# A change to a kernel

A Trainium2 kernel in raw Bass. Each change is traced through the code before it is run; then its result is given, and at the end why.

## The inputs

From the reference program:

~~~python
kernel_name = 'mk_gnn_preln_d2_gnn_r8_2edf58'
~~~

The reference program's inputs, by name, type and shape:

~~~text
x: float32 [12500, 32]
src: int32 [400000]
dst: int32 [400000]
edge_attr_3: float32 [400000, 3]
edge_weight: float32 [400000]
L0_gnn_Wq: float32 [32, 32]
L0_gnn_Wk: float32 [32, 32]
L0_gnn_Wv: float32 [32, 32]
L0_gnn_Wo: float32 [32, 32]
L1_gnn_w1: float32 [1, 64]
L1_gnn_b1: float32 [64]
L1_gnn_w2: float32 [64, 384]
L1_gnn_b2: float32 [384]
~~~

## The kernel

This version passes the check below. Parts that the changes do not touch are left out, as marked.

~~~python
from contextlib import ExitStack
from math import pi, sqrt
import concourse.bass as bass
from concourse import mybir
FP32 = mybir.dt.float32
BF16 = mybir.dt.bfloat16
FP16 = mybir.dt.float16
I32 = mybir.dt.int32
U32 = mybir.dt.uint32
ALU = mybir.AluOpType
ACT = mybir.ActivationFunctionType
AX = mybir.AxisListType
P = 128
# ... lines 14 to 17 left out
GROUP = 4
# ... lines 19 to 21 left out
T = 54
SLOTS = 3132
CHUNKS = SLOTS // T
PAIRS = CHUNKS // 2
EDGES_PAD = P * SLOTS
# ... lines 27 to 38 left out
BURST = 9
ROWW = 128
SP_, SC_ = 116, 27
BB = BLOCKS + 1
# ... lines 43 to 47 left out
SUMS = HEADS * HC
# ... lines 49 to 60 left out
assert CHUNKS * T == SLOTS and 2 * PAIRS == CHUNKS and GPC * TRI == T and SP_ * SC_ * ROWW == EDGES_PAD
# ... lines 62 to 85 left out
def power_of_two(v, step, x):
    step(v.tensor_scalar(x, x, 1.0e-12, None, ALU.max))
    step(v.tensor_scalar(x.bitcast(I32), x.bitcast(I32), 0x7F800000, None, ALU.bitwise_and))
# ... lines 89 to 92 left out
def normalise(nc, vec, step, squares, x, h, mean, var, root_asked, root_done, asked):
    step(nc.vector.tensor_reduce(mean[:, :], x, axis=AX.X, op=ALU.add))
# ... lines 95 to 97 left out
    step(nc.vector.tensor_reduce(var[:, :], squares, axis=AX.X, op=ALU.add))
# ... lines 99 to 104 left out
def prologue(nc, a, k):
    with ExitStack() as ctx:
        sb = lambda name, shape, dt=FP32: ctx.enter_context(nc.sbuf_tensor(name, shape, dt))
        pb = lambda name, shape, dt=FP32: ctx.enter_context(nc.psum_tensor(name, shape, dt))
        sem = lambda name: ctx.enter_context(nc.semaphore(name))
# ... lines 110 to 112 left out
        zeros = sb("zeros", [P, SLOTS])
# ... lines 114 to 119 left out
        samp_i, samp = sb("samp_i", [SP_, SC_], I32), sb("samp", [SP_, SC_])
        starts_i, starts = sb("starts_i", [SP_, P + 1], I32), sb("starts", [SP_, P + 1])
        lows_i, lows = sb("lows_i", [SP_, BB], I32), sb("lows", [SP_, BB])
# ... lines 123 to 127 left out
        nid_i, nid = sb("nid_i", [P, BB], I32), sb("nid", [P, BB])
        row, row_i = sb("row", [P, BB]), sb("row_i", [P, BB], I32)
        drow = sb("drow", [P, BB, ROWW], I32)
# ... lines 131 to 133 left out
        first_at, first_i = sb("first_at", [P, BLOCKS]), sb("first_i", [P, BLOCKS], I32)
        last_at = sb("last_at", [P, BLOCKS])
        pair = sb("pair", [P, BLOCKS, 2])
        mine_i, mine = sb("mine_i", [P, 1], I32), sb("mine", [P, 1])
        edge_i, last_dst, prev_dst = sb("edge_i", [P, 1], I32), sb("last_dst", [P, 1], I32), sb("prev_dst", [P, 1], I32)
# ... lines 139 to 156 left out
        with nc.Block() as block:
            @block.sync
            def _(sp):
# ... lines 160 to 165 left out
                dst = a["dst"].rearrange("(p s) -> p s", s=SLOTS)
                with nc.allow_non_contiguous_dma(reason="one word per partition"):
                    sp.dma_start(mine_i[:, :], dst[:, 0:1]).then_inc(ends_loaded, 16)
                    sp.dma_start(last_dst[:, :], dst[:, SLOTS - 1:SLOTS]).then_inc(ends_loaded, 16)
                    sp.dma_start(prev_dst[:, :], a["dst_ext"][0:EDGES_PAD].rearrange("(p s) -> p s", s=SLOTS)[:, 0:1]).then_inc(ends_loaded, 16)
# ... lines 171 to 179 left out
            def _(pool):
# ... lines 181 to 184 left out
                nc.gpsimd.iota(edge_i[:, :], pattern=[[0, 1]], base=0, channel_multiplier=SLOTS).then_inc(consts_ready, 1)
# ... lines 186 to 190 left out
                for b in range(BB):
                    nc.gpsimd.indirect_dma_start(
                        drow[:, b, :], None, a["dst_rows"],
                        bass.IndirectOffsetOnAxis(ap=row_i[:, b:b + 1].bitcast(U32), axis=0),
# ... lines 195 to 197 left out
                for b in range(BLOCKS):
                    if b == BLOCKS - 10:
# ... lines 200 to 202 left out
                        mine_at = bass.IndirectOffsetOnAxis(ap=mine_i[:, :].bitcast(U32), axis=0)
# ... lines 204 to 207 left out
                    nc.gpsimd.indirect_dma_start(
                        a["qexp"], bass.IndirectOffsetOnAxis(ap=first_i[:, b:b + 1].bitcast(U32), axis=0),
# ... lines 210 to 213 left out
            def _(act):
                step = chain(act, act_done)
                act.wait_ge(pool_done, 1)
                rows = a["qexp"][0:EDGES_PAD, :].rearrange("(p s) c -> p (s c)", s=SLOTS)
                for j in range(D):
                    act.dma_start(rows[:, j * SLOTS:(j + 1) * SLOTS], zeros[:, :]).then_inc(q_filled, 16)
                act.wait_ge(root_asked, 1)
                nc.scalar.activation(var[:, :], var[:, :], ACT.Sqrt).then_inc(root_done, 1)
                with act.Fori(0, TURNS) as i:
# ... lines 223 to 227 left out
                    nc.scalar.activation(
                        q[:, bass.ds(i * (BATCH * GROUP), BATCH * GROUP), :].rearrange("p (g j) c -> p g j c", j=GROUP),
# ... lines 230 to 232 left out
            def _(pe):
                pe.wait_ge(onehots, 1)
                for s in range(SC_):
                    nc.tensor.matmul(psC[:, 0:BB], above[:, s, 0:P], ones[:, :], start=(s == 0), stop=False)
                    last = nc.tensor.matmul(psC[:, 0:BB], here[:, s, :], less[:, s, :], start=False, stop=(s == SC_ - 1))
                last.then_inc(counted, 1)
                pe.wait_ge(w_loaded, 16 * GROUP * 3)
                pe.wait_ge(pool_done, 4)
                with pe.Fori(0, TURNS) as i:
                    pe.wait_ge(staged, i + 1)
                    for g in range(BATCH):
                        last = nc.tensor.transpose(psT[:, (g * P) // 512, (g * P) % 512:(g * P) % 512 + P],
                                                   stage[:, g, :], ident[:, :])
                    last.then_inc(turned, 1)
                    pe.wait_ge(hT_ready, i + 1)
                    for g in range(BATCH):
                        last = nc.tensor.matmul(psM[:, g, 0:GROUP * 3 * D], hT[:, g, :],
                                                wqkv[:, :, :].rearrange("p j c -> p (j c)"), start=True, stop=True)
                    last.then_inc(projected, 1)
            @block.vector
            def _(vec):
# ... lines 254 to 263 left out
                step(v.tensor_reduce(part[:, :], above[:, :, :], axis=AX.X, op=ALU.add))
# ... lines 265 to 276 left out
                with vec.Fori(0, TURNS) as i:
                    v.tensor_copy(stage[:, :, :].rearrange("p g n -> p (g n)"),
                                  hs[:, bass.ds(i * (BATCH * GROUP), BATCH * GROUP), :].rearrange("p b c -> p (b c)")
                                  ).then_inc(staged, 1)
                    vec.wait_ge(q_out, i + 1)
                    v.tensor_copy(
                        kv[:, bass.ds(i * (BATCH * GROUP), BATCH * GROUP), :].rearrange("p (g j) c -> p g j c", j=GROUP),
# ... lines 284 to 286 left out
                for g in range(PARTS):
# ... lines 288 to 290 left out
                    step(v.tensor_reduce(ptr[:, at], below[:, :, :], axis=AX.X, op=ALU.add))
                    step(v.scalar_tensor_tensor(out=ptr[:, at], in0=row[:, at], scalar=float(ROWW), in1=ptr[:, at], op0=ALU.mult, op1=ALU.add))
                    part_lo, part_hi = max(0, g * PART - 1), (g + 1) * PART - 1
                    lo, hi, at = ptr[:, part_lo:part_hi], ptr[:, part_lo + 1:part_hi + 1], slice(part_lo, part_hi)
                    step(v.tensor_tensor(some[:, at], hi, lo, ALU.is_gt))
                    step(v.tensor_scalar(first_at[:, at], some[:, at], -FAR, FAR, ALU.mult, ALU.add))
                    step(v.tensor_tensor(first_at[:, at], first_at[:, at], lo, ALU.add))
                    step(v.tensor_copy(first_i[:, at], first_at[:, at]))
                    vec.sem_inc(first_asked, 1)
                lo, hi = ptr[:, 0:BLOCKS], ptr[:, 1:BB]
                step(v.tensor_scalar(last_at[:, :], hi, -1.0 - EDGES_PAD, None, ALU.add))
                step(v.tensor_tensor(last_at[:, :], last_at[:, :], some[:, :], ALU.mult))
                step(v.tensor_scalar(last_at[:, :], last_at[:, :], float(EDGES_PAD), None, ALU.add))
                step(v.tensor_copy(k["last_i"][:, :], last_at[:, :]))
                step(v.tensor_copy(pair[:, :, 0], lo))
                step(v.tensor_copy(pair[:, :, 1], hi))
                vec.sem_inc(table_asked, 1)
                vec.wait_ge(ends_loaded, 48)
                step(v.tensor_tensor(k["whole"][:, :], last_dst[:, :], prev_dst[:, :], ALU.is_equal))
                vec.wait_ge(own_here, 16)
                step(v.tensor_copy(mine[:, :], edge_i[:, :]))
                step(v.tensor_scalar(cross[:, 2:3], own[:, 1:2], -1.0, None, ALU.add))
                step(v.tensor_copy(k["end_i"][:, :], cross[:, 2:3]))
                step(v.tensor_tensor(cross[:, 0:1], own[:, 0:1], mine[:, :], ALU.is_lt))
                step(v.tensor_scalar(mine[:, :], mine[:, :], float(SLOTS), None, ALU.add))
                step(v.tensor_tensor(cross[:, 1:2], cross[:, 2:3], mine[:, :], ALU.is_lt))
                step(v.tensor_tensor(cross[:, 0:1], cross[:, 0:1], cross[:, 1:2], ALU.mult))
                step(v.tensor_scalar(cross[:, 0:1], cross[:, 0:1], -FAR, FAR, ALU.mult, ALU.add))
                step(v.tensor_tensor(cross[:, 0:1], cross[:, 0:1], cross[:, 2:3], ALU.add))
                step(v.tensor_copy(k["patch_i"][:, :], cross[:, 0:1]))
def attention(nc, a, k):
    with ExitStack() as ctx:
        sb = lambda name, shape, dt=FP32: ctx.enter_context(nc.sbuf_tensor(name, shape, dt))
        sem = lambda name: ctx.enter_context(nc.semaphore(name))
        T1 = T + 1
        src_i = [sb(f"src_i{b}", [P, T], I32) for b in range(2)]
        kv = [sb(f"kv{b}", [P, T, 2 * D]) for b in range(2)]
        dst_i = [sb(f"dst_i{b}", [P, T1], I32) for b in range(2)]
        attr = [sb(f"attr{b}", [P, T, 3]) for b in range(2)]
        qin = [sb(f"qin{b}", [P, T, D]) for b in range(2)]
        same = sb("same", [P, T1])
        pen = sb("pen", [P, T1])
        pen_c = sb("pen_c", [P, HEADS, T1])
        qseed = sb("qseed", [P, D, T1])
        psQ, psD = (ctx.enter_context(nc.psum_tensor(n, [P, 2048], FP32)) for n in ("psQ", "psD"))
        qrun = psQ[:, 0:D * T1].rearrange("p (c t) -> p c t", t=T1)
        weight = psQ[:, WEIGHT_AT:WEIGHT_AT + HEADS * T].rearrange("p (h t) -> p h t", t=T)
        decay_c = psD[:, 0:SUMS * T1].rearrange("p (c t) -> p c t", t=T1)
        qk = sb("qk", [P, HEADS, T, DH])
        score = sb("score", [P, HEADS, T1])
        decay = sb("decay", [P, HEADS, T1])
        rel = sb("rel", [P, HEADS, T])
        ev, sums = sb("ev", [P, HEADS, HC, T1]), k["sums"]
        peak = k["peak"]
        out = [sb(f"out{b}", [P, T, STATE]) for b in range(2)]
        sq, rn = sb("sq", [P, T, 3]), sb("rn", [P, T])
        frame = [sb(f"frame_out{b}", [P, T, 9]) for b in range(2)]
        sgn, inv, xy = sb("sgn", [P, T]), sb("inv", [P, T]), sb("xy", [P, T])
        zrow = sb("zrow", [2, STATE])
        w1, b1, scale = sb("w1", [P, 1]), sb("b1", [P, 1]), sb("scale", [P, 1])
        w_all, tops, scale0, ones_row = sb("w_all", [P, SLOTS]), sb("tops", [P, 3]), sb("scale0", [1, 1]), sb("ones_row", [1, P])
        w_row = [sb(f"w_row{q}", [P, PIECE]) for q in range(2)]
        high = [sb(f"high{q}", [P, PIECE], FP16) for q in range(2)]
        low = [sb(f"low{q}", [P, PIECE], FP16) for q in range(2)]
        units = psD[:, 0:PIECE]
        src_loaded, dst_loaded, attr_loaded, q_loaded, kv_here, stored = (
            [sem(f"{n}{b}") for b in range(2)] for n in ("src_loaded", "dst_loaded", "attr_loaded", "q_loaded", "kv_here", "stored"))
        kv_free, dst_free, attr_free, q_free = (sem(n) for n in ("kv_free", "dst_free", "attr_free", "q_free"))
        flags_ready, spread_ready, q_scanned, exps_asked, exps_ready = (sem(n) for n in (
            "flags_ready", "spread_ready", "q_scanned", "exps_asked", "exps_ready"))
        sums_ready, sums_copied, rn_asked, rn_ready = (sem(n) for n in ("sums_ready", "sums_copied", "rn_asked", "rn_ready"))
        frame_ready, frame_free = sem("frame_ready"), sem("frame_free")
        w_here, hid_stored = ([sem(f"{n}{q}") for q in range(2)] for n in ("w_here", "hid_stored"))
        w_loaded, scale_steps, scale_back = (sem(n) for n in ("w_loaded2", "scale_steps", "scale_back"))
        units_ready, high_ready, split_done = sem("units_ready"), sem("high_ready"), sem("split_done")
        frame_stored = [sem(f"frame_stored{b}") for b in range(2)]
        vec_done, zrow_set, chunk_begun = sem("vec_done2"), sem("zrow_set"), sem("chunk_begun")
        edges = lambda name: a[name].rearrange("(p s) -> p s", s=SLOTS)
        with nc.Block() as block:
            @block.sync
            def _(sp):
                base = a["dst_ext"]
                before = base[0:EDGES_PAD].rearrange("(p s) -> p s", s=SLOTS)
                def load_src(b, at):
                    sp.dma_start(src_i[b][:, :], edges("src")[:, bass.ds(at, T)]).then_inc(src_loaded[b], 16)
                def load_w(q, chunk):
                    for h in range(2):
                        sp.dma_start(w_row[q][h * HID:(h + 1) * HID, :],
                                     a["wT"][bass.ds(chunk * (T * P) + (2 * q + h) * PIECE, PIECE)].rearrange("(o n) -> o n", o=1).to_broadcast([HID, PIECE])
                                     ).then_inc(w_here[q], 16)
                def store_units(q, chunk):
                    for h in range(2):
                        frm, to = slice(h * HID, (h + 1) * HID), slice((2 * q + h) * PIECE, (2 * q + h + 1) * PIECE)
                        sp.dma_start(a["hid"][bass.ds(chunk * P, HID), to], high[q][frm, :]).then_inc(hid_stored[q], 16)
                        sp.dma_start(a["hid"][bass.ds(chunk * P + HID, HID), to], low[q][frm, :]).then_inc(hid_stored[q], 16)
                load_src(0, 0)
                load_src(1, T)
                sp.dma_start(w_all[:, :], a["wT"].rearrange("(p s) -> p s", s=SLOTS)).then_inc(w_loaded, 16)
                for half in (slice(0, HID), slice(HID, P)):
                    sp.dma_start(w1[half, :], a["w1"]).then_inc(w_loaded, 16)
                    sp.dma_start(b1[half, :], a["b1"]).then_inc(w_loaded, 16)
                load_w(0, 0)
                load_w(1, 0)
                def body(i, last):
                    for b in range(2):
                        at = i * (2 * T) + b * T
                        sp.wait_ge(dst_free, i * 2 + b + 1)
                        sp.dma_start(dst_i[b][:, 0:T], before[:, bass.ds(at, T)]).then_inc(dst_loaded[b], 16)
                        sp.dma_start(dst_i[b][:, T:T1], edges("dst")[:, bass.ds(at + (T - 1), 1)], allow_slow_non_contiguous=True).then_inc(dst_loaded[b], 16)
                        sp.wait_ge(attr_free, i * 2 + b + 1)
                        sp.dma_start(attr[b][:, :, :].rearrange("p t c -> p (t c)"),
                                     a["attr"].rearrange("(p s) c -> p (s c)", s=SLOTS)[:, bass.ds(at * 3, 3 * T)]).then_inc(attr_loaded[b], 16)
                        sp.wait_ge(q_free, i * 2 + b + 1)
                        sp.dma_start(qin[b][:, :, :].rearrange("p t c -> p (t c)"),
                                     a["qexp"].rearrange("(p s) c -> p (s c)", s=SLOTS)[:, bass.ds(at * D, D * T)]).then_inc(q_loaded[b], 16)
                        sp.wait_ge(frame_ready, i * 2 + b + 1)
                        sp.dma_start(a["frame"].rearrange("(p s) c -> p (s c)", s=SLOTS)[:, bass.ds(at * 9, 9 * T)],
                                     frame[b][:, :, :].rearrange("p t c -> p (t c)")).then_inc(frame_stored[b], 16)
                        for q in range(2):
                            sp.wait_ge(split_done, i * 4 + b * 2 + q + 2)
                            store_units(q, i * 2 + b)
                            if not (last and b == 1):
                                load_w(q, i * 2 + (b + 1))
                        sp.wait_ge(frame_stored[b], i * 16 + 16)
                        sp.sem_inc(frame_free, 1)
                        if not last:
                            sp.wait_ge(kv_here[b], i * (16 * T) + 16 * T)
                            load_src(b, i * (2 * T) + (b + 2) * T)
                pairs(sp, body)
                for q in range(2):
                    sp.wait_ge(hid_stored[q], 64 * (CHUNKS + 1))
            @block.gpsimd
            def _(pool):
                with pool.Fori(0, PAIRS) as i:
                    for b in range(2):
                        pool.wait_ge(src_loaded[b], i * 16 + 16)
                        pool.wait_ge(kv_free, i * 2 + b + 1)
                        pool.sem_inc(chunk_begun, 1)
                        for t in range(T):
                            nc.gpsimd.indirect_dma_start(
                                kv[b][:, t, :], None, a["kv"],
                                bass.IndirectOffsetOnAxis(ap=src_i[b][:, t:t + 1].bitcast(U32), axis=0)).then_inc(kv_here[b], 16)
            @block.tensor
            def _(pe):
                pe.wait_ge(scale_steps, 1)
                for j in range(3):
                    turn = nc.tensor.matmul(psD[0:1, j * P:(j + 1) * P], tops[:, j:j + 1], k["ident"][:, :], start=True, stop=True)
                turn.then_inc(scale_back, 1)
                pe.wait_ge(scale_steps, 2)
                nc.tensor.matmul(psD[:, 512:513], ones_row[:, :], scale0[:, :], start=True, stop=True).then_inc(scale_back, 1)
            @block.scalar
            def _(act):
                act.wait_ge(zrow_set, 1)
                for b in range(2):
                    act.dma_start(a["state"][EDGES_PAD + b:EDGES_PAD + b + 1, :], zrow[b:b + 1, :]).then_inc(stored[b], 16)
                act.sem_inc(q_free, 2)
                act.wait_ge(scale_steps, 3)
                with act.Fori(0, PAIRS) as i:
                    for b in range(2):
                        c1 = i * 2 + b + 1
                        act.wait_ge(rn_asked, c1)
                        nc.scalar.activation(rn[:, :], rn[:, :], ACT.Sqrt).then_inc(rn_ready, 1)
                        act.wait_ge(flags_ready, c1)
                        act.wait_ge(q_scanned, c1)
                        nc.scalar.activation(qrun, spread_front(same[:, :], D), ACT.Copy).then_inc(spread_ready, 1)
                        nc.scalar.activation(pen_c[:, :, :], spread_front(pen[:, :], HEADS), ACT.Copy).then_inc(spread_ready, 1)
                        act.wait_ge(q_loaded[b], i * 16 + 16)
                        nc.scalar.activation(qseed[:, :, 1:T1], qin[b][:, :, :].rearrange("p t c -> p c t"), ACT.Copy).then_inc(spread_ready, 1)
                        act.wait_ge(spread_ready, c1 * 3)
                        act.sem_inc(q_free, 1)
                        for q in range(2):
                            act.wait_ge(w_here[q], i * 64 + b * 32 + 32)
                            act.wait_ge(split_done, i * 4 + b * 2 + q + 1)
                            nc.scalar.activation(units, w_row[q][:, :], ACT.Relu, bias=b1[:, :], scale=w1[:, :]).then_inc(units_ready, 1)
# ... lines 465 to 474 left out
                        act.wait_ge(stored[b], i * 16 + 16)
# ... lines 476 to 478 left out
                        act.dma_start(a["state"][0:EDGES_PAD, :].rearrange("(p s) c -> p (s c)", s=SLOTS)[:, bass.ds(i * (2 * T * STATE) + b * (T * STATE), T * STATE)],
                                      out[b][:, :, :].rearrange("p t c -> p (t c)")).then_inc(stored[b], 16)
                for b in range(2):
                    act.wait_ge(stored[b], 16 * (PAIRS + 1))
            @block.vector
            def _(vec):
                v = nc.vector
                step = chain(vec, vec_done)
                step(v.memset(zrow[:, :], 0.0))
                vec.sem_inc(zrow_set, 1)
                step(v.tensor_copy(qseed[:, :, 0], k["q_first"][:, :]))
                step(v.memset(peak[:, :, T:T1], -BIG))
                step(v.memset(sums[:, :, T:T1], 0.0))
                step(v.memset(same[:, :], 0.0))
                step(v.memset(decay[:, :, :], -BIG))
                for primed, n in ((kv_free, 2), (dst_free, 2), (attr_free, 2), (frame_free, 2), (q_scanned, 1), (sums_copied, 2),
                                  (split_done, 1), (hid_stored[0], 64), (hid_stored[1], 64)):
                    vec.sem_inc(primed, n)
                step(v.memset(ones_row[:, :], 1.0))
                vec.wait_ge(w_loaded, 80)
                for j, x in enumerate((w_all, w1, b1)):
                    step(v.tensor_reduce(tops[:, j:j + 1], x[:, :], axis=AX.X, op=ALU.max, apply_absolute_value=True))
                vec.sem_inc(scale_steps, 1)
                vec.wait_ge(scale_back, 1)
                at0 = lambda n: k["tops0"][:, n:n + 1]
                step(v.tensor_reduce(k["tops0"][:, 0:3], psD[0:1, 0:3 * P].rearrange("p (j n) -> p j n", j=3), axis=AX.X, op=ALU.max))
                step(v.tensor_tensor(at0(0), at0(0), at0(1), ALU.mult))
                step(v.tensor_tensor(at0(0), at0(0), at0(2), ALU.add))
                power_of_two(v, step, at0(0))
                step(v.reciprocal(at0(5), at0(0)))
                step(v.tensor_scalar(scale0[:, :], at0(5), TOP, None, ALU.mult))
                vec.sem_inc(scale_steps, 1)
                vec.wait_ge(scale_back, 2)
                step(v.tensor_copy(scale[:, :], psD[:, 512:513]))
                step(v.tensor_scalar(w1[:, :], w1[:, :], scale[:, :], None, ALU.mult))
                step(v.tensor_scalar(b1[:, :], b1[:, :], scale[:, :], None, ALU.mult))
                vec.sem_inc(scale_steps, 1)
                steps = 34
                base = step.count[0]
                with vec.Fori(0, PAIRS) as i:
                    step = chain(vec, vec_done, base + i * (2 * steps))
                    for b in range(2):
                        c1 = i * 2 + b + 1
                        at = i * (2 * T) + b * T
                        vec.wait_ge(attr_loaded[b], i * 16 + 16)
                        step(v.tensor_tensor(sq[:, :, :], attr[b][:, :, :], attr[b][:, :, :], ALU.mult))
                        step(v.tensor_reduce(rn[:, :], sq[:, :, :], axis=AX.X, op=ALU.add))
                        vec.sem_inc(rn_asked, 1)
                        vec.wait_ge(dst_loaded[b], i * 32 + 32)
                        step(v.tensor_tensor(same[:, 1:T1], dst_i[b][:, 1:T1], dst_i[b][:, 0:T], ALU.is_equal))
                        vec.sem_inc(dst_free, 1)
                        step(v.tensor_scalar(pen[:, :], same[:, :], BIG, -BIG, ALU.mult, ALU.add))
                        vec.sem_inc(flags_ready, 1)
                        step(v.tensor_copy(k["same"][:, bass.ds(i * 2 + b, 1), :].rearrange("p c t -> p (c t)"), same[:, :]))
                        vec.wait_ge(rn_ready, c1)
                        step(v.reciprocal(rn[:, :], rn[:, :]))
                        vec.wait_ge(frame_free, c1)
                        fr = frame[b]
                        nx, ny, nz = fr[:, :, 0], fr[:, :, 1], fr[:, :, 2]
                        step(v.tensor_tensor(fr[:, :, 0:2], attr[b][:, :, 1:3], spread(rn[:, :], 2), ALU.mult))
                        step(v.tensor_tensor(nz, attr[b][:, :, 0], rn[:, :], ALU.mult))
                        vec.sem_inc(attr_free, 1)
                        step(v.tensor_scalar(sgn[:, :], nz, 0.0, 2.0, ALU.is_ge, ALU.mult))
                        step(v.tensor_scalar(sgn[:, :], sgn[:, :], -1.0, None, ALU.add))
                        step(v.tensor_tensor(inv[:, :], sgn[:, :], nz, ALU.add))
                        step(v.reciprocal(inv[:, :], inv[:, :]))
                        step(v.scalar_tensor_tensor(out=xy[:, :], in0=ny, scalar=-1.0, in1=inv[:, :], op0=ALU.mult, op1=ALU.mult))
                        step(v.tensor_tensor(fr[:, :, 6], xy[:, :], nx, ALU.mult))
                        step(v.tensor_tensor(xy[:, :], xy[:, :], ny, ALU.mult))
                        step(v.tensor_tensor(fr[:, :, 7], xy[:, :], sgn[:, :], ALU.add))
                        step(v.tensor_scalar(fr[:, :, 8], ny, -1.0, None, ALU.mult))
                        step(v.scalar_tensor_tensor(out=fr[:, :, 5], in0=nx, scalar=-1.0, in1=sgn[:, :], op0=ALU.mult, op1=ALU.mult))
                        step(v.tensor_tensor(fr[:, :, 4], fr[:, :, 6], sgn[:, :], ALU.mult))
                        step(v.tensor_tensor(xy[:, :], nx, inv[:, :], ALU.mult))
                        step(v.tensor_tensor(xy[:, :], xy[:, :], fr[:, :, 5], ALU.mult))
                        step(v.tensor_scalar(fr[:, :, 3], xy[:, :], 1.0, None, ALU.add))
                        vec.sem_inc(frame_ready, 1)
                        vec.wait_ge(spread_ready, c1 * 3)
                        flat = lambda x: x[:, :, :].rearrange("p c t -> p (c t)")
                        step(v.tensor_tensor_scan(flat(qrun), flat(qrun), flat(qseed), 0.0, ALU.mult, ALU.add))
                        step(v.tensor_copy(qseed[:, :, 0], qrun[:, :, T]))
                        for q in range(2):
                            vec.wait_ge(high_ready, i * 4 + b * 2 + q + 1)
                            vec.wait_ge(hid_stored[q], i * 128 + b * 64 + 64)
                            v.tensor_tensor(low[q][:, :], units, high[q][:, :], ALU.subtract).then_inc(split_done, 1)
                        vec.wait_ge(kv_here[b], i * (16 * T) + 16 * T)
                        step(v.tensor_tensor(qk[:, :, :, :], qrun[:, :, 1:T1].rearrange("p (h d) t -> p h t d", d=DH),
                                             kv[b][:, :, 0:D].rearrange("p t (h d) -> p h t d", d=DH), ALU.mult))
                        step(v.tensor_reduce(score[:, :, 1:T1], qk[:, :, :, :], axis=AX.X, op=ALU.add))
                        step(v.tensor_copy(score[:, :, 0], peak[:, :, T]))
                        vec.wait_ge(sums_copied, c1 * 2)
                        step(v.tensor_tensor_scan(flat(peak), flat(pen_c), flat(score), -BIG, ALU.add, ALU.max))
                        step(v.tensor_tensor(decay[:, :, 1:T1], peak[:, :, 0:T], pen_c[:, :, 1:T1], ALU.add))
                        step(v.tensor_tensor(decay[:, :, 1:T1], decay[:, :, 1:T1], peak[:, :, 1:T1], ALU.subtract))
                        step(v.tensor_tensor(rel[:, :, :], score[:, :, 1:T1], peak[:, :, 1:T1], ALU.subtract))
                        vec.sem_inc(q_scanned, 1)
                        vec.sem_inc(exps_asked, 1)
                        vec.wait_ge(exps_ready, c1 * 3)
                        step(v.tensor_tensor(ev[:, :, 0:DH, 1:T1], kv[b][:, :, D:2 * D].rearrange("p t (h d) -> p h d t", d=DH),
                                             weight.rearrange("p h (o t) -> p h o t", o=1).to_broadcast([P, HEADS, DH, T]), ALU.mult))
                        vec.sem_inc(kv_free, 1)
                        step(v.tensor_copy(ev[:, :, :, 0], sums[:, :, T].rearrange("p (h c) -> p h c", c=HC)))
                        step(v.tensor_tensor_scan(flat(sums), flat(decay_c), ev[:, :, :, :].rearrange("p h c t -> p (h c t)"), 0.0, ALU.mult, ALU.add))
                        vec.sem_inc(sums_ready, 1)
                    assert step.count[0] == 2 * steps, step.count[0]
                vec.wait_ge(sums_copied, CHUNKS * 2 + 2)
def node_attention(nc, a, k):
    with ExitStack() as ctx:
        sb = lambda name, shape, dt=FP32: ctx.enter_context(nc.sbuf_tensor(name, shape, dt))
        pb = lambda name, shape, dt=FP32: ctx.enter_context(nc.psum_tensor(name, shape, dt))
        sem = lambda name: ctx.enter_context(nc.semaphore(name))
        per_turn = BATCH * GROUP
        blocks_of = lambda i: min(per_turn, BLOCKS - i * per_turn)
        tail = sb("tail", [P, 3, SUMS])
        rows = sb("rows", [SUMS, 3, P])
        peaks, totals = sb("peaks", [SUMS, P + 1]), sb("totals", [SUMS, P + 1])
        shrink, gain = sb("shrink", [SUMS, P]), sb("gain", [SUMS, P])
        carry = sb("carry", [P, 2, SUMS])
# ... lines 597 to 617 left out
        with nc.Block() as block:
# ... lines 619 to 630 left out
            def _(pool):
                step = chain(pool, pool_done)
                step(nc.gpsimd.memset(wo[:, :, :], 0.0))
                nc.gpsimd.indirect_dma_start(patch[:, :], None, a["state"], bass.IndirectOffsetOnAxis(
                    ap=k["end_i"][:, :].bitcast(U32), axis=0)).then_inc(patch_here, 16)
                pool.wait_ge(patch_ready, 1)
                nc.gpsimd.indirect_dma_start(a["state"], bass.IndirectOffsetOnAxis(
                    ap=k["patch_i"][:, :].bitcast(U32), axis=0), patch[:, :], None,
                    bounds_check=EDGES_PAD - 1, oob_is_err=False).then_inc(patched, 16)
                pool.wait_ge(patched, 16)
                for b in range(BLOCKS):
                    nc.gpsimd.indirect_dma_start(state[:, b, :], None, a["state"], bass.IndirectOffsetOnAxis(
                        ap=k["last_i"][:, b:b + 1].bitcast(U32), axis=0)).then_inc(states_here[b // per_turn], 16)
# ... lines 644 to 658 left out
            def _(pe):
                pe.wait_ge(tail_ready, 1)
                for n in range(3):
                    last = nc.tensor.transpose(psA[0:SUMS, n, :], tail[:, n, :], ident[:, :])
                last.then_inc(turned, 1)
# ... lines 664 to 667 left out
                for i in range(TURNS):
                    pe.wait_ge(staged, i + 1)
                    for g in range(BATCH):
                        last = nc.tensor.transpose(psT[:, g // 4, (g % 4) * P:(g % 4 + 1) * P], stage[:, g, :], ident[:, :])
                    last.then_inc(stage_turned, 1)
                    pe.wait_ge(hT_ready, i + 1)
                    for g in range(BATCH):
                        last = nc.tensor.matmul(psM[:, g // 4, (g % 4) * P:(g % 4 + 1) * P], hT[:, g, :],
                                                wo[:, :, :].rearrange("p j c -> p (j c)"), start=True, stop=True)
                    last.then_inc(projected, 1)
# ... lines 678 to 736 left out
def tensor_product(nc, a, k):
    with ExitStack() as ctx:
        sb = lambda name, shape, dt=FP32: ctx.enter_context(nc.sbuf_tensor(name, shape, dt))
        pb = lambda name, shape, dt=FP32: ctx.enter_context(nc.psum_tensor(name, shape, dt))
        sem = lambda name: ctx.enter_context(nc.semaphore(name))
# ... lines 742 to 748 left out
        src_i = sb("src4", [P, 2, T], I32)
        src_all = sb("src_all", [P, SLOTS + T], I32)
# ... lines 751 to 768 left out
        feat_here, frame_here, stacked = ([sem(f"{n}{b}") for b in range(2)] for n in ("feat_here", "frame_here", "stacked"))
        src_here, src_ready = sem("src_here4"), sem("src_ready4")
        feat_free, frame_free, stored = sem("feat_free"), sem("frame_free4"), sem("stored4")
# ... lines 772 to 776 left out
        seeded, vec_done, chunk_begun = sem("seeded"), sem("vec_done4"), sem("chunk_begun4")
        with nc.Block() as block:
            @block.sync
            def _(sp):
                sources = a["src"].rearrange("(p s) -> p s", s=SLOTS)
                frames = a["frame"].rearrange("(p s) c -> p (s c)", s=SLOTS)
                def load_frame(b, at):
                    sp.dma_start(frame[b][:, :, :].rearrange("p t c -> p (t c)"), frames[:, bass.ds(at * 9, 9 * T)]).then_inc(frame_here[b], 16)
                def stack_up(r, pack, chunk, h, first=False):
# ... lines 786 to 788 left out
                    sp.dma_start(stack[:, r, :], a["hid"][bass.ds(chunk * P, P), cols]).then_inc(stacked[r], 16)
                    sp.dma_start(capped[0:HID, r, :], a["hid"][bass.ds(chunk * P, HID), cols]).then_inc(stacked[r], 16)
                sp.dma_start(src_i[:, :, :].rearrange("p b t -> p (b t)"), sources[:, 0:2 * T]).then_inc(src_ready, 16)
                for half in (slice(0, HID), slice(HID, P)):
                    sp.dma_start(raw[half, 0, :], a["w2"]).then_inc(w_loaded, 16)
                sp.dma_start(raw[0:HID, 1, :], a["w2"]).then_inc(w_loaded, 16)
                sp.dma_start(raw[HID:P, 1, :], a["b2"].to_broadcast([HID, 384])).then_inc(w_loaded, 16)
                load_frame(0, 0)
                load_frame(1, T)
                sp.dma_start(src_all[:, 0:SLOTS], sources).then_inc(src_here, 16)
                sp.dma_start(src_all[:, SLOTS:SLOTS + T], sources[:, 0:T]).then_inc(src_here, 16)
                for h in range(PACKS):
                    stack_up(h % 2, h, 0, h, h < 2)
                def body(i, last):
                    for b in range(2):
                        c1 = i * 2 + b + 1
                        if not (last and b == 1):
                            for h in range(PACKS):
                                pack = (b + 1) * PACKS + h
                                stack_up(pack % 2, i * (2 * PACKS) + pack, i * 2 + (b + 1), h)
                        if not last:
                            sp.wait_ge(frame_free, c1)
                            load_frame(b, i * (2 * T) + (b + 2) * T)
                pairs(sp, body)
            @block.gpsimd
            def _(pool):
                pool.wait_ge(src_ready, 16)
                with pool.Fori(0, PAIRS) as i:
                    for b in range(2):
                        pool.wait_ge(src_ready, i * 2 + b + 15)
                        pool.wait_ge(feat_free, i * 2 + b + 1)
                        pool.sem_inc(chunk_begun, 1)
                        for t in range(T):
                            nc.gpsimd.indirect_dma_start(
                                feat[b][:, t, :], None, a["h2"],
                                bass.IndirectOffsetOnAxis(ap=src_i[:, b, t:t + 1].bitcast(U32), axis=0)).then_inc(feat_here[b], 16)
                            if (t + 1) % BURST == 0 and t + 1 < T:
                                pool.wait_ge(feat_here[b], i * (16 * T) + 16 * (t + 1))
                                pool.sem_inc(chunk_begun, 1)
            @block.tensor
            def _(pe):
                def radial(i, g):
                    pack, slot = g // GPP, g // GPP % 2
                    if g % GPP == 0:
                        pe.wait_ge(stacked[slot], (i + pack // 2) * 32 + 32)
                    pe.wait_ge(prod_done, 3 * (i * (2 * GPP) + g) + 3)
                    for t in range(TRI):
                        at = ((g % GPP) * TRI + t) * P
                        nc.tensor.matmul(psR[:, g % 2, t, 0:384], stack[:, slot, at:at + P], whigh[:, :], start=True, stop=False)
                        last_mm = nc.tensor.matmul(psR[:, g % 2, t, 0:384], capped[:, slot, at:at + P], wlow[:, :], start=False, stop=True)
                    last_mm.then_inc(radial_ready, 1)
                def sums(i, s):
                    r, q = s % 2, i * (2 * SPP) + s
                    pe.wait_ge(sum_free, q + 2)
                    pe.wait_ge(prod_done, q * 6 + 12)
                    order = [j for j in range(FOLDS[s], JC) if not JC // 2 <= j < JC // 2 + FOLDS[s]]
                    for n, j in enumerate(order):
                        nc.tensor.matmul(psS[:, 0:GC].rearrange("p (t c) -> p t c", c=COLS), ident[:, :], prod[r][:, :, j, :], start=(n == 0), stop=False)
                    pe.wait_ge(prod_ready, q + 1)
                    for j in range(FOLDS[s]):
                        last_mm = nc.tensor.matmul(psS[:, 0:GC].rearrange("p (t c) -> p t c", c=COLS), ident[:, :], prod[r][:, :, j, :], start=False, stop=(j == FOLDS[s] - 1))
                    last_mm.then_inc(sum_ready, 1)
                pe.wait_ge(scales_steps, 1)
                nc.tensor.matmul(psS[0:1, 0:P], tops[:, :], ident[:, :], start=True, stop=True).then_inc(scales_back, 1)
                pe.wait_ge(scales_steps, 2)
                nc.tensor.matmul(psS[:, 0:3], ones_row[:, :], scales0[:, 1:4], start=True, stop=True).then_inc(scales_back, 1)
                pe.wait_ge(scales_steps, 3)
                radial(0, 0)
                radial(0, 1)
                def body(i, last):
                    for s in range(2 * SPP):
                        for g in (2 * s + 2, 2 * s + 3):
                            if not last or g < 2 * GPP:
# ... lines 862 to 867 left out
            def _(act):
                act.wait_ge(zrow_set, 1)
                act.dma_start(a["state2"][EDGES_PAD:EDGES_PAD + 1, :], zrow[:, :]).then_inc(stored, 16)
# ... lines 871 to 876 left out
                def scalars(b, c):
                    act.wait_ge(feat_here[b], (c - b) * (8 * T) + 16 * T)
# ... lines 879 to 888 left out
                def flags(c, reads):
                    act.wait_ge(axes_read, reads)
                    nc.scalar.activation(same_c, spread_front(k["same"][:, bass.ds(c, 1), :].rearrange("p c t -> p (c t)"), VU), ACT.Copy).then_inc(flags_ready, 1)
                def store(c, at):
                    act.wait_ge(scanned, c * (D // VU) + (D // VU) + 1)
                    act.wait_ge(stored, c * 16 + 16)
                    nc.scalar.activation(out[:, :, :], run[:, :, 1:T1].rearrange("p c t -> p t c"), ACT.Copy).then_inc(run_copied, 1)
                    act.wait_ge(run_copied, c + 2)
                    act.dma_start(a["state2"][0:EDGES_PAD, :].rearrange("(p s) c -> p (s c)", s=SLOTS)[:, bass.ds(at * D, T * D)],
                                  out[:, :, :].rearrange("p t c -> p (t c)")).then_inc(stored, 16)
# ... lines 899 to 903 left out
                def body(i, first, last):
                    for b in range(2):
                        c = i * 2 + b
                        at = i * (2 * T) + b * T
                        more = not (last and b == 1)
# ... lines 909 to 933 left out
                store(CHUNKS - 1, SLOTS - T)
                act.wait_ge(stored, 16 * (CHUNKS + 1))
            @block.vector
            def _(vec):
# ... lines 938 to 966 left out
                step(v.tensor_reduce(tops[:, :], new[:, 1, :], axis=AX.X, op=ALU.max, apply_absolute_value=True))
# ... lines 968 to 970 left out
                step(v.tensor_reduce(at0(3), psS[0:1, 0:HID], axis=AX.X, op=ALU.max))
# ... lines 972 to 995 left out
                def components(step, b, c, n, copies, at=None):
                    def add_up(n):
                        return v.tensor_reduce(ops[b][:, :, n * JC + VU:(n + 1) * JC], parts[:, :, n, :].rearrange("p t (i u) -> p t u i", i=3), axis=AX.X, op=ALU.add)
                    if n < 3:
                        if n == 0:
                            vec.wait_ge(feat_here[b], (c - b) * (8 * T) + 16 * T)
                            if at is not None:
                                v.tensor_copy(src_i[:, b, :], src_all[:, bass.ds(at, T)]).then_inc(src_ready, 1)
# ... lines 1004 to 1038 left out
                def finish(step, b, c, n, copies):
# ... lines 1040 to 1052 left out
                    elif n == 4:
                        vec.wait_ge(scanned, c * (D // VU) + 1)
                        step(v.tensor_copy(seed[:, :, 0], run[:, :, T]), hold=False)
                        step(v.tensor_reduce(seed[:, VU:D, 1:T1].rearrange("p x t -> p t x"),
                                             parts[:, :, :, :].rearrange("p t n x -> p t x n"), axis=AX.X, op=ALU.add), hold=False)
# ... lines 1058 to 1066 left out
                vec.wait_ge(src_here, 32)
# ... lines 1068 to 1073 left out
                def body(i, first, last):
                    step = chain(vec, vec_done, base + i * (2 * per_chunk) - (0 if first else of_finish))
                    for b in range(2):
                        c = i * 2 + b
                        ahead_at = None if last else i * (2 * T) + (b + 3) * T
                        for s in range(SPC):
# ... lines 1080 to 1083 left out
                            if not (last and b == 1):
# ... lines 1085 to 1093 left out
def node_sums(nc, a, k):
    with ExitStack() as ctx:
        sb = lambda name, shape, dt=FP32: ctx.enter_context(nc.sbuf_tensor(name, shape, dt))
        pb = lambda name, shape, dt=FP32: ctx.enter_context(nc.psum_tensor(name, shape, dt))
        sem = lambda name: ctx.enter_context(nc.semaphore(name))
# ... lines 1099 to 1109 left out
        with nc.Block() as block:
# ... lines 1111 to 1119 left out
            def _(pool):
                nc.gpsimd.indirect_dma_start(patch[:, :], None, a["state2"], bass.IndirectOffsetOnAxis(
                    ap=k["end_i"][:, :].bitcast(U32), axis=0)).then_inc(patch_here, 16)
                pool.wait_ge(patch_ready, 1)
                nc.gpsimd.indirect_dma_start(a["state2"], bass.IndirectOffsetOnAxis(
                    ap=k["patch_i"][:, :].bitcast(U32), axis=0), patch[:, :], None,
                    bounds_check=EDGES_PAD - 1, oob_is_err=False).then_inc(patched, 16)
                pool.wait_ge(patched, 16)
                for b in range(BLOCKS):
                    nc.gpsimd.indirect_dma_start(state[:, b, :], None, a["state2"], bass.IndirectOffsetOnAxis(
                        ap=k["last_i"][:, b:b + 1].bitcast(U32), axis=0)).then_inc(sums_here[b // per_turn], 16)
# ... lines 1131 to 1162 left out
def gnn_kernel(nc, a):
    with ExitStack() as ctx:
        sb = lambda name, shape, dt=FP32: ctx.enter_context(nc.sbuf_tensor(name, shape, dt))
        k = {
# ... lines 1167 to 1169 left out
            "last_i": sb("last_i", [P, BLOCKS], I32),
            "whole": sb("whole", [P, 1]),
            "end_i": sb("end_i", [P, 1], I32),
            "patch_i": sb("patch_i", [P, 1], I32),
# ... lines 1174 to 1185 left out
def kernel(x, src, dst, edge_attr_3, edge_weight, L0_gnn_Wq, L0_gnn_Wk, L0_gnn_Wv, L0_gnn_Wo,
# ... lines 1187 to 1195 left out
    weights = padded(edge_weight, EDGES_PAD).reshape(P, SLOTS)
    arrays = {
        "x": padded(x, NODES_PAD),
        "src": padded(src, EDGES_PAD),
# ... lines 1200 to 1219 left out
~~~

## The check

Each version is built for the chip and then run in the instruction-level simulator with its race detector on. The run must end, and the outputs must be finite and agree with the reference within bounds. A version can fail by a data race, a semaphore race, a deadlock, NaN or inf, wrong values, a read of memory that it has not written, or a refusal by the build. The simulator fills memory that was never written with NaN and refuses most reads of bytes that still belong to an earlier tile.

## Change 1, to the kernel above

~~~diff
--- before.py
+++ after.py
@@ -823,7 +823,7 @@
                                 feat[b][:, t, :], None, a["h2"],
                                 bass.IndirectOffsetOnAxis(ap=src_i[:, b, t:t + 1].bitcast(U32), axis=0)).then_inc(feat_here[b], 16)
                             if (t + 1) % BURST == 0 and t + 1 < T:
-                                pool.wait_ge(feat_here[b], i * (16 * T) + 16 * (t + 1))
+                                pool.wait_ge(feat_here[b], i * (16 * T) + 16 * t)
                                 pool.sem_inc(chunk_begun, 1)
             @block.tensor
             def _(pe):
~~~

### Trace

1. The diff has one hunk, in `tensor_product`, gpsimd block. `pool.wait_ge(feat_here[b], i * (16 * T) + 16 * (t + 1))` becomes `... + 16 * t`. It touches the semaphores `feat_here0/1` and the pacing of the gathers into `feat[b]`. No buffer, shape, bank or index changes.

2. Positions of the wait. T = 54 and BURST = 9, so `(t + 1) % BURST == 0 and t + 1 < T` holds at t = 8, 17, 26, 35, 44. t = 53 is excluded. There are five waits per chunk and CHUNKS = 3132 / 54 = 58 chunks, PAIRS = 29.

3. First trip, i = 0, b = 0. Gathers t = 0..8 are issued, each with `.then_inc(feat_here[b], 16)`, for 9 * 16 = 144. The old wait asked for 16 * 9 = 144, the whole sum issued, and only all nine completions can give it. The new wait asks for 128 while up to 144 can arrive. At t = 17 the sum issued is 288, old value 288, new value 272. At t = 44 these are 720, 720 and 704.

4. Middle trip, i = 14, b = 1: base 14 * 864 = 12096. At t = 8 the sum issued is 12240 and the new wait is 12224. Last trip, i = 28: base 24192; at t = 44 the sum issued is 24912 and the wait 24896. Every such wait is one gather short of what is in flight.

5. Can the value always be reached? It is below the sum already issued on the same queue, so the wait ends. No deadlock.

6. Which increments meet 128? If gathers completed strictly in order, gathers 0..7 would. The Trainium skill page on DMA says that DMAs through one engine or queue are not ordered in completion, and that each of up to 16 engines posts its own +1. It warns that with several DMAs in flight on one semaphore, a later one's early completions can fill the count of an earlier one. So 128 of the 144 increments can be any eight gathers, or parts of all nine. Nothing before the wait orders gather 7 against gather 8: both read `src_i[:, b, t:t + 1]` and write different rows `feat[b][:, t, :]`, issued back to back.

7. Does the following wait repair it? At t = 17 the pool has issued 18 gathers and asks for 272; the missing 16 may belong to gather 8 or to gather 17. The ambiguity stays through t = 44. The full count is asked only by `act.wait_ge(feat_here[b], (c - b) * (8 * T) + 16 * T)` and the same vector wait. For c = 0 that is 864 = 54 * 16, all gathers. For c = 57, b = 1: 56 * 432 + 864 = 25056 = 29 * 864, again all.

8. Does data suffer? The readers named in step 7 wait for the complete count before use, and the refill `v.tensor_copy(src_i[:, b, :], src_all[...])` also follows the full vector wait. The next chunk of the same b is held by `pool.wait_ge(feat_free, i * 2 + b + 1)`; the lines that increment it are left out, but the diff does not move them. Values therefore should stay right, and no data access is newly exposed in the printed lines. The shortened wait precedes only `pool.sem_inc(chunk_begun, 1)` and more gathers; any waiter on `chunk_begun` is left out.

9. Is a harmless partial wait still a fault under the check? The check names semaphore races apart from data races: a wait that different increments can meet. Test against other waits: `kv_here[b]` is asked only for `i * (16 * T) + 16 * T`, all 54 gathers; `w_loaded` 80 equals five DMAs; `w_here[q]` advances by 32 for two DMAs, the next load being held by `split_done`; `states_here[b // per_turn]` splits one stream into a semaphore per group; `stored[b]` has one semaphore per buffer. Each of these counts is the complete sum of its issued increments, so none shows the ambiguity of step 6. The changed wait does, on the first burst.

10. Remaining places: `src_ready` starts at 16 by one DMA, waited in full before the loop; `i * 2 + b + 15` then needs only ordered vector increments. Untouched and closed.

11. Weighing: no hang, no build rule, no wrong value follows. The fault is the wait for 128 with nine unordered gathers posting 144 on `feat_here0`, present on every schedule and met at t = 8 of the first chunk. The residual doubt is whether the detector treats gathers of one Pool queue as ordered. The forecast is a semaphore race.

Verdict before the run: it fails with a semaphore race (chance of passing: 13 in 100).

### Result

The version failed with a semaphore race.

~~~text
SemaphoreRace: Pool (I-3213) waits for semaphore $211 feat_here0 >= 128, which can be met by Pool (I-3183) (incremented it to 16), Pool (I-3186) (incremented it to 32), Pool (I-3189) (incremented it to 48), Pool (I-3192) (incremented it to 64), Pool (I-3195) (incremented it to 80), Pool (I-3198) (incremented it to 96), Pool (I-3201) (incremented it to 112), Pool (I-3204) (incremented it to 128) and also by Pool (I-3186) (incremented it to 32), Pool (I-3189) (incremented it to 48), Pool (I-3192) (incremented it to 64), Pool (I-3195) (incremented it to 80), Pool (I-3198) (incremented it to 96), Pool (I-3201) (incremented it to 112), Pool (I-3204) (incremented it to 128), Pool (I-3207) (incremented it to 144): on hardware the wait may pass after either.
~~~

## Trying a fix

Step 6 found this: Pool I-3213 waits for `feat_here0` >= 128 after nine gathers, I-3183 to I-3207, which post 144. The wait must stand where only gathers 0..7 are issued; moving it before gather `t` keeps `16 * t`.

~~~diff
--- before.py
+++ after.py
@@ -820,9 +820,10 @@
                         pool.sem_inc(chunk_begun, 1)
                         for t in range(T):
+                            if (t + 1) % BURST == 0 and t + 1 < T:
+                                pool.wait_ge(feat_here[b], i * (16 * T) + 16 * t)
                             nc.gpsimd.indirect_dma_start(
                                 feat[b][:, t, :], None, a["h2"],
                                 bass.IndirectOffsetOnAxis(ap=src_i[:, b, t:t + 1].bitcast(U32), axis=0)).then_inc(feat_here[b], 16)
                             if (t + 1) % BURST == 0 and t + 1 < T:
-                                pool.wait_ge(feat_here[b], i * (16 * T) + 16 * t)
                                 pool.sem_inc(chunk_begun, 1)
             @block.tensor
~~~

At each of the five waits exactly `t` gathers of the chunk are issued, so `16 * t` is their whole sum, and gather `t` is ordered after the wait. It stays in flight past `chunk_begun`, whose count is unchanged. Up to ten gathers can be in flight after t = 44, though `attention` issues 54 without a wait. The remaining doubt is what left-out waiters on `chunk_begun` take to be finished; that seems to be pacing only. Chance of passing: 90 in 100.

The patched version passed the check.

The run confirms that five waits with their value `16 * t` pass once gather `t` is issued after them; the patched version was not run on a chip. It cures the fault but gives up the overlap of gather `t` with the gathers before its wait. "Up to ten gathers" holds within one chunk. The waits of the next chunk are on the other semaphore of `feat_here`, so, where `feat_free` lets that chunk run, the eight gathers before its first wait can join these ten, 18 in all. That `chunk_begun` is pacing only was a guess at left-out lines.

## Why change 1 failed

The deciding rule is the message's: two different sets of increments can meet one wait. The Trainium skill page on DMA gives the ground: completion is not FIFO per issuing engine, since each of up to 16 engines posts its own +1, so DMAs in flight on one semaphore can fill each other's count. Before the change, `16 * (t + 1)` equalled the whole sum issued, which only the full set can give.

On the printed lines only the checker objects, since the printed readers of `feat[b]` wait for all 54 gathers. Any waiter on `chunk_begun` is left out, and a chip was not run.

The trace in hindsight. The forecast was right. Step 6 decided it, with the values of step 3. The recount agrees: 272 against 288, 704 against 720, 12224 against 12240, 24896 against 24912, and 25056 = 29 * 864. Step 8 rests partly on left-out lines for `feat_free` and `chunk_begun`, and step 9 reads the use of `states_here` from its increments, since its waits are left out. The result settles the doubt of step 11 for this wait: the detector does not take the increments of gathers of one Pool queue, in flight on one semaphore, as landing in order. The patched version bears this out: with the same value, placed before gather `t`, the wait passes the check.

To carry over. When a change lowers a wait on a semaphore that several DMAs in flight share, compare the new value with the sum issued up to that point; if it is smaller and nothing orders their completions, different DMAs can meet it, even where later readers wait for the full count.
